# A change to a kernel

A Trainium2 kernel in raw Bass. Each change is traced through the code before it is run; then its result is given, and at the end why.

## The inputs

From the reference program:

~~~python
kernel_name = 'mk_gnn_resnorm_d4_gnn_r32_20a787'
~~~

The reference program's inputs, by name, type and shape:

~~~text
x: float32 [6250, 64]
src: int32 [100000]
dst: int32 [100000]
edge_attr_32: float32 [100000, 32]
edge_type_2: int32 [100000]
L0_gnn_relation_emb: float32 [2, 64]
L0_gnn_att_w: float32 [128, 1]
L0_gnn_att_b: float32 [1]
L0_gnn_W_w: float32 [64, 64]
L0_gnn_W_b: float32 [64]
L1_gnn_W_std: float32 [64, 64]
L1_gnn_a_src_std: float32 [64]
L1_gnn_a_dst_std: float32 [64]
L1_gnn_b_std: float32 [64]
L1_gnn_W_skip: float32 [128, 64]
L1_gnn_a_src_skip: float32 [64]
L1_gnn_a_dst_skip: float32 [64]
L1_gnn_b_skip: float32 [64]
L2_gnn_Wq: float32 [64, 64]
L2_gnn_bq: float32 [64]
L2_gnn_Wk: float32 [64, 64]
L2_gnn_bk: float32 [64]
L2_gnn_Wf: float32 [64, 64]
L2_gnn_bf: float32 [64]
L3_gnn_Wq: float32 [3, 64, 64]
L3_gnn_Wk: float32 [3, 64, 64]
L3_gnn_Wv: float32 [3, 64, 64]
L3_gnn_Wo: float32 [3, 64, 64]
L3_gnn_We: float32 [3, 32, 4]
L3_gnn_Wem: float32 [3, 160, 32]
L3_gnn_bem: float32 [3, 32]
L3_gnn_gn: float32 [3, 64]
L3_gnn_bn: float32 [3, 64]
L3_gnn_ge: float32 [3, 32]
L3_gnn_be: float32 [3, 32]
~~~

## The kernel

This version passes the check below. Parts that the changes do not touch are left out, as marked.

~~~python
from contextlib import ExitStack, contextmanager
import math
import numpy as np
import concourse.bass as bass
from concourse import mybir
F32 = mybir.dt.float32
I32 = mybir.dt.int32
BF16 = mybir.dt.bfloat16
ALU = mybir.AluOpType
ACT = mybir.ActivationFunctionType
AX = mybir.AxisListType
P = 128
N, E, D, DE, NH = 6250, 100000, 64, 32, 4
C = -(-N // P)
NP = P * C
K = 28
CHUNKS = 28
KT = K * CHUNKS
EP = P * KT
LOOPS = CHUNKS // 2
BIG = 1.0e30
REP = 4
# ... lines 23 to 70 left out
    def signals(self, names, pairs="", prefix=""):
# ... lines 72 to 74 left out
    def sbuf(self, name, shape, dtype=F32):
        return self.ctx.enter_context(scratch(self.nc, name, shape, dtype))
# ... lines 77 to 84 left out
def phase(nc):
    with ExitStack() as ctx:
# ... lines 87 to 89 left out
        with nc.Block(no_gpsimd_drain=True) as block:
            @block.gpsimd
            def _(gp):
                gp.dma_reset()
                for first, last in runs(h.num for h in s.sems):
                    gp.sem_clear(range(first, last + 1))
# ... lines 96 to 99 left out
def edge_rows(dram):
    return dram[0:EP, :].rearrange("(p k) w -> p k w", p=P)
def edge_rows_after(dram, n):
    return dram[n:EP + n, :].rearrange("(p k) w -> p k w", p=P)
def offset(ap):
    return bass.IndirectOffsetOnAxis(ap=ap, axis=0)
def bc(ap, n):
    return ap.unsqueeze(len(ap.shape)).to_broadcast([*ap.shape, n])
def mid(ap, n):
    return ap.unsqueeze(1).to_broadcast([ap.shape[0], n, ap.shape[1]])
def flat(ap):
    return ap.rearrange("p a b -> p (a b)")
# ... lines 112 to 118 left out
    return (work, later), (halves, dict(pairs=[P, 2, K, P]))
def start(nc, g, a):
    with phase(nc) as ph:
        tables, hots = start_tiles()
        work, later = ph.shared("work", *tables)
        halves, pairs = ph.shared("hots", *hots)
        later.update(pairs)
        later["b_rows"] = ph.sbuf("b_rows", [P, 2, K, D])[:]
        banks = ph.psum("banks", [P, 8, 512])[:]
        ph.now = ph.block(drained=False)
        ready = prepare(nc, g, a, ph, banks, work, halves, later["b_rows"])
# ... lines 130 to 136 stand in the diff
    lo_f, hi_f, work = (x[:, 0:KT] for x in (lo_f, hi_f, work))
    lo_hot, hi_hot, iota_w = (halves[n].bitcast(BF16) for n in "lo_hot hi_hot iota_w".split())
    iota_i = ph.sbuf("iota_i", [P, P], I32)
# ... lines 140 to 146 left out
    zeros = ph.sbuf("zeros", [P, 1568])
    empty = ph.sbuf("empty", [1, 72])
    count = ph.sbuf("count", [P, C])
    nonempty = ph.sbuf("nonempty", [P, C])
    sums = ph.sbuf("sums", [P, 4, C])
# ... lines 152 to 160 stand in the diff
    def _(sp):
        sp.dma_start(dst_i, a["dst_ext"]).then_inc(s["dst_loaded"], 16)
        sp.dma_start(src_i, a["src_pad"]).then_inc(s["loaded"], 16)
        sp.dma_start(typ_i, a["type_pad"]).then_inc(s["loaded"], 16)
        sp.dma_start(g.x[:], node_rows(a["x_pad"])).then_inc(s["loaded"], 16)
        sp.dma_start(gat_wT[:], a["gat_wT"]).then_inc(s["loaded"], 16)
        sp.dma_start(gat_a[:], a["gat_a"]).then_inc(s["loaded"], 16)
        sp.dma_start(g.gat_w[:, 0, 0:D], a["gat_w_skip"]).then_inc(s["loaded"], 16)
# ... lines 169 to 174 stand in the diff
        act.dma_start(g.d_b64[0:EP, :].rearrange("(p k) w -> p (k w)", p=P).rearrange("p (r x) -> p r x", x=1568),
                      mid(zeros[:], KT * D // 1568)).then_inc(s["b_zeroed"], 16)
        for r in range(REP):
            act.dma_start(g.d_acc[r][0:2 * NP, :].rearrange("(p k) w -> p (k w)", p=P)
                          .rearrange("p (r x) -> p r x", x=1568),
                          mid(zeros[:], 2 * C * D // 1568)).then_inc(s["acc_zeroed"], 16)
            act.dma_start(g.d_acc[r][2 * NP:, :], zeros[:, 0:D]).then_inc(s["acc_zeroed"], 16)
        act.dma_start(g.d_b1[0:EP, :].rearrange("(p k) w -> p (k w)", p=P), zeros[:, 0:KT]).then_inc(s["zeroed"], 16)
        n = 1
        for d in (g.d_b1, g.d_b64, g.d_b96):
            act.dma_start(d[EP:EP + 2 * K, :], zeros[0:2 * K, 0:d.shape[1]]).then_inc(s["zeroed"], 16)
            n += 1
        for d in (g.d_e66, g.d_e72):
            w = d.shape[1]
            act.dma_start(d[EP + 1:, :], zeros[:, 0:w]).then_inc(s["zeroed"], 16)
# ... lines 190 to 195 left out
    def _(gp):
# ... lines 197 to 202 left out
        for k in range(K):
            gp.indirect_dma_start(b_rows[:, 0, k, :], None, g.d_x[:, :],
                                  offset(dst_i[:, 1 + k:2 + k])).then_inc(s["first_rows"], 16)
        gp.wait_ge(s["first_rows"], 16 * K)
    @block.vector
    def _(v):
        link = Link(v, s["dve_link"])
# ... lines 210 to 212 left out
        nc.vector.memset(zeros[:], 0.0).then_inc(s["zeros_set"], 1)
# ... lines 214 to 224 left out
        with v.Fori(0, LOOPS) as t:
            for b in range(2):
                cols = bass.ds((2 * t + b) * K, K)
                v.wait_ge(s["onehot_used"][b], t + 1)
                nc.vector.tensor_tensor(lo_hot[:, b], iota_w[:], mid(lo_b[:, cols], P), ALU.is_equal)
                nc.vector.tensor_tensor(hi_hot[:, b], iota_w[:, 0:C, :], mid(hi_b[:, cols], C),
                                        ALU.is_equal).then_inc(s["onehot_ready"][b], 1)
# ... lines 232 to 242 left out
        nc.vector.tensor_copy(sums[:, 0], count[:]).then_inc(s["ready"], 1)
# ... lines 244 to 255 left out
        nc.vector.tensor_copy(g.idx_first[:], sums[:, 3]).then_inc(s["firsts_ready"], 1)
# ... lines 257 to 260 left out
        def table_row(out, ids, lo, lo_f, hi_f):
            link(nc.vector.tensor_scalar(lo, ids, P - 1, None, ALU.bitwise_and))
            link(nc.vector.tensor_tensor(hi_f, ids, lo, ALU.subtract))
            link(nc.vector.tensor_scalar(lo_f, lo, float(C), None, ALU.mult))
            link(nc.vector.scalar_tensor_tensor(out, hi_f, 1.0 / P, lo_f, ALU.mult, ALU.add))
        v.wait_ge(s["loaded"], 16 * LOADS)
# ... lines 267 to 281 stand in the diff
        link(nc.vector.tensor_scalar(g.cut[:], g.same[:, 0:KT], -1.0, BIG, ALU.add, ALU.mult))
        link(nc.vector.tensor_tensor(work[:], dst_f[:, 2:KT + 2], dst_f[:, 1:KT + 1], ALU.is_equal))
        link(nc.vector.scalar_tensor_tensor(work[:], work[:], 4.0 * EP, kpos[:], ALU.mult, ALU.add))
        link(nc.vector.tensor_reduce(bnd[:, 0:1], work[:], AX.X, ALU.min))
# ... lines 286 to 288 left out
        link(nc.vector.tensor_tensor(bnd[:, 3:4], bnd[:, 0:1], bnd[:, 2:3], ALU.subtract))
# ... lines 290 to 293 left out
        nc.vector.tensor_scalar(bnd[:, 5:6], bnd[:, 4:5], -1.0, BIG, ALU.add, ALU.mult).then_inc(s["ready"], 1)
# ... lines 295 to 299 left out
    def _(pe):
        for b in range(2):
            pe.sem_inc(s["onehot_used"][b], 1)
        pe.wait_ge(s["dve_link"], 1)
        nc.tensor.matmul(ps_hist[:, 0:C], zero_hot[:], zero_hot[:, 0:C], start=True, stop=False)
        with pe.Fori(0, LOOPS) as t:
            for b in range(2):
                pe.wait_ge(s["onehot_ready"][b], t + 1)
                for k in range(K):
                    mm = nc.tensor.matmul(ps_hist[:, 0:C], lo_hot[:, b, :, k], hi_hot[:, b, :, k],
                                          start=False, stop=False)
                mm.then_inc(s["onehot_used"][b], 1)
        nc.tensor.matmul(ps_hist[:, 0:C], zero_hot[:], zero_hot[:, 0:C],
                         start=False, stop=True).then_inc(s["hist_done"], 1)
# ... lines 314 to 319 stand in the diff
                         start=True, stop=True)
        nc.tensor.matmul(ps_w[:, 0:2], gat_wT[:, 0:2 * D], gat_a[:, 0:2], start=True, stop=True)
# ... lines 322 to 324 left out
def layer0_edges(nc, g, a, ph, banks, tiles, ready):
    BANK = 8
    SG = [(k, min(k + BANK, K)) for k in range(0, K, BANK)]
    KG = [(k, k + 4) for k in range(0, K, 4)]
    SG_BANKS = len(SG)
# ... lines 330 to 333 left out
    b_rows, pairs, earlier, sums = (tiles[n] for n in "b_rows pairs earlier sums".split())
    b_f = ph.sbuf("b_f", [P, 2, D, K])
    key_f = ph.sbuf("key_f", [P, 2, K])
# ... lines 337 to 345 left out
    dot = ph.sbuf("dot", [P, C])
    prime = ph.sbuf("prime", [1, 2 * REP])
    ps_key, ps_sum, ps_same = (banks[:, 0], banks[:, 1]), banks[:, 2:2 + SG_BANKS], (banks[:, 6], banks[:, 7])
# ... lines 349 to 353 left out
    def _(sp):
        sp.dma_start(relw[:], a["rel_rows"].partition_broadcast(P)).then_inc(s["loaded"], 16)
        sp.dma_start(att_b[:], a["att_b"].partition_broadcast(P)).then_inc(s["loaded"], 16)
        sp.wait_ge(s["x_spread"], 16 * C)
        with sp.Fori(0, LOOPS) as t:
            for b in range(2):
                cols = bass.ds((2 * t + b) * K, K)
# ... lines 361 to 363 left out
    def _(v):
# ... lines 365 to 382 left out
        with v.Fori(0, LOOPS) as t:
            for b in range(2):
                chunk = 2 * t + b
                link = Link(v, s["dve_link"], chunk * LINKS)
                cols = bass.ds(chunk * K, K)
# ... lines 388 to 397 left out
                first = b_f[:, b, :, 0]
                link(nc.vector.scalar_tensor_tensor(first, g.seed[:, 0:D], g.same[:, bass.ds(chunk * K, 1)], first,
                                                    ALU.mult, ALU.add))
                for f0, f1 in SPREAD:
                    part = flat(b_f[:, b, f0:f1, :])
# ... lines 403 to 419 left out
                nc.vector.tensor_copy(idx[:, b], idx_f[:]).then_inc(s["idx_ready"][b], 1)
                assert link.n == LINKS, link.n
    @block.tensor
    def _(pe):
        for b in range(2):
            pe.sem_inc(s["pairs_used"][b], 1)
        with pe.Fori(0, LOOPS) as t:
            for b in range(2):
                chunk = 2 * t + b
                pe.wait_ge(s["keys_f"], chunk + 1)
                for i, (k0, k1) in enumerate(KG):
                    if i >= 2:
                        pe.wait_ge(s["pairs_ready"], len(KG) * chunk + i - 1)
                    for k in range(k0, k1):
                        mm = nc.tensor.matmul(ps_key[i % 2][:, (k - k0) * P:(k - k0 + 1) * P],
# ... lines 435 to 440 left out
                for i, (k0, k1) in enumerate(SG):
                    for k in range(k0, k1):
                        mm = nc.tensor.matmul(ps_sum[:, i, (k - k0) * D:(k - k0 + 1) * D],
# ... lines 444 to 448 left out
        act.sem_inc(s["b_turned"], 1)
# ... lines 450 to 470 left out
    def _(gp):
# ... lines 472 to 475 left out
        gp.wait_ge(ready["firsts_ready"], 1)
        gp.wait_ge(ready["loaded"], 16 * 7)
# ... lines 478 to 480 left out
        gp.wait_ge(ready["acc_zeroed"], 16 * 2 * REP)
        with gp.Fori(0, LOOPS) as t:
            for b in range(2):
                chunk = 2 * t + b
                gp.wait_ge(s["idx_ready"][b], t + 1)
                gp.wait_ge(s["sums_copied"], chunk + 2)
                for k in range(K):
# ... lines 488 to 492 left out
                    gp.sem_inc(s["pool_steps"], 1)
                    gp.indirect_dma_start(g.d_acc[r][:, :], offset(idx[:, b, k:k + 1]), sums[:, b, k, :], None,
                                          compute_op=ALU.add).then_inc(added[b][r], 16)
        for r in range(REP):
            for b in range(2):
                gp.wait_ge(added[b][r], 16 * (PER * LOOPS + 1))
        gp.wait_ge(s["x_spread"], 16 * C)
NG = 7
GC = C // NG
GROUPS = [(j * GC, (j + 1) * GC) for j in range(NG)]
COLS = {"gat": 4}
PICKED = max(COLS.values())
SETS = 7
SET = C // SETS
assert SETS * SET == C
def edge_tiles(kind, update=False, clear=None, **_):
    X = COLS.get(kind, 0)
    H = NH if kind == "multi" else 1
    R = D + 2 * H
    TW = {"gat": D + 2, "dot": 2 * D, "multi": 2 * D + DE if update else 2 * D}[kind]
    BW = {"gat": 1, "dot": D, "multi": D + DE if update else D}[kind]
    EW = DE if kind == "multi" else 1
    tiles = dict(b_rows=[P, K, BW], b_f=[P, 2, BW, K], values=[P, 2, R, K], state=[P, 2, K, R],
                 prod=[P, K, D if kind != "gat" else 1], e_rows=[P, 2, K, EW],
# ... lines 517 to 523 stand in the diff
    FZ = D + H
    R = FZ + H
    table = {"gat": g.d_t66, "dot": g.d_t128, "multi": g.d_t160 if update else g.d_t128}[kind]
    TW = table.shape[1]
    v0 = TW - D if kind != "gat" else 0
    k0 = TW - 2 * D
    spread = {"gat": g.d_b1, "dot": g.d_b64, "multi": g.d_b96 if update else g.d_b64}[kind]
    BW = spread.shape[1]
    seed0 = D + 1 if kind == "gat" else 0
    states = g.d_e72 if kind == "multi" else g.d_e66
    multi = kind == "multi"
# ... lines 535 to 549 left out
    LINES = [(k, k + K // 4) for k in range(0, K, K // 4)]
    X = COLS.get(kind, 0)
    KG = K - X
# ... lines 553 to 560 stand in the diff
    idx = ph.sbuf("idx", [P, 2, K], I32)
    given = ph.sbuf("given", [P, FZ])
    maxima = ph.sbuf("maxima", [P, H, K + 1])
# ... lines 564 to 566 left out
    stat = ph.sbuf("stat", [P, 2, K])
    w_em = ph.sbuf("w_em", [P, P if update else 1])
    w_e = ph.sbuf("w_e", [P, 16])
# ... lines 570 to 582 stand in the diff
    weights = ps_w[:, 0:H * K].rearrange("p (h k) -> p h k", k=K)
    keep_z = ps_w[:, H * K:2 * H * K].rearrange("p (h k) -> p h k", k=K)
    keep = flat(ps_keep)[:, 0:(H * FR if multi else FR) * K].rearrange("p (f k) -> p f k", k=K)
    def e_columns(b, q):
        return e_rows[:, b, 4 * q:4 * q + 4, :].rearrange("p k f -> p (k f)")
    block = ph.now
    def pairs(eng, body):
        with eng.Fori(0, LOOPS - 1 if X else LOOPS) as t:
            for b in range(2):
                body(t, b, True)
# ... lines 593 to 598 stand in the diff
            sp.dma_start(w_e[:], a["w_e"]).then_inc(s["loaded"], 16)
# ... lines 600 to 605 stand in the diff
        for c in range(2):
# ... lines 607 to 628 stand in the diff
        if update:
            sp.wait_ge(s["e_stored"][0], 16 * (LOOPS + 1))
            sp.dma_start(e_rows[:, 0], edge_rows(g.d_edge)[:, 0:K, :]).then_inc(s["e_loaded"][0], 16)
    @block.gpsimd
    def _(gp):
        def gather(t, b, columns):
            gp.wait_ge(s["rows_used"][b], t + 1)
            gp.wait_ge(s["idx_ready"][b], t + 1)
            gp.sem_inc(s["pool_steps"], 1)
            for k in range(columns):
                gp.indirect_dma_start(rows[:, b, k, :], None, table[:, :],
                                      offset(idx[:, b, k:k + 1])).then_inc(s["gathered"][b], 16)
# ... lines 641 to 646 left out
        gp.wait_ge(ready["spread_done"], 16 * C)
        gp.wait_ge(ready["seeded"], 16)
        gp.wait_ge(s["gathered"][0], 16 * (KG * LOOPS + X))
        gp.wait_ge(s["gathered"][1], 16 * KG * LOOPS)
    @block.scalar
    def _(act):
        def turn_e(n):
            for half, (q0, q1) in enumerate(HALVES):
                act.wait_ge(s["e_turned"], 2 * n + half + 1)
                nc.scalar.copy(flat(e_T[:, q0:q1, :]), ps_eT[:, 0:(q1 - q0) * P]).then_inc(s["e_copied"], 1)
        def widen_mask(start):
            nc.scalar.copy(same_w[:, :, 1:], mid(g.same[:, bass.ds(start + 1, K - 1)], MR)).then_inc(s["mask_ready"], 1)
        def turn_b(chunk, b):
            act.wait_ge(s["b_loaded"], 16 * (chunk + 1))
            nc.scalar.copy(b_f[:, b], b_rows[:].rearrange("p k f -> p f k")).then_inc(s["b_turned"], 1)
        for b in range(2):
# ... lines 663 to 675 stand in the diff
            turn_b(b, b)
        if update:
            turn_e(0)
        def one(t, b, more):
            chunk = 2 * t + b
            cols = bass.ds(chunk * K, K)
            act.wait_ge(s["spread_done"], (PARTS + 1) * (chunk + 1))
            widen_mask((chunk + 1) * K)
            if multi and not update:
                turn_e(chunk)
            if update:
                act.wait_ge(s["pre_ready"], chunk + 1)
                nc.scalar.activation(flat(pre[:]), flat(pre[:]), ACT.Gelu_apprx_tanh).then_inc(s["gelu_done"], 1)
                act.wait_ge(s["centred"], chunk + 1)
                nc.scalar.activation(flat(sq[:]), flat(pre[:]), ACT.Square).then_inc(s["squared"], 1)
                act.wait_ge(s["var_ready"], chunk + 1)
                nc.scalar.activation(stat[:, 1], stat[:, 1], ACT.Sqrt).then_inc(s["rooted"], 1)
                turn_e(2 * chunk + 1)
                act.wait_ge(s["e_ready"][b], t + 1)
                act.dma_start(edge_rows(g.d_edge)[:, cols, :], e_rows[:, b]).then_inc(s["e_stored"][b], 16)
            act.wait_ge(s["logits_done"], chunk + 1)
            nc.scalar.activation(weights, factors[:, 1], ACT.Exp)
            if multi:
                nc.scalar.activation(keep_z[:, :, 1:], factors[:, 0, :, 1:], ACT.Exp)
            nc.scalar.activation(first_f[:], factors[:, 0, :, 0], ACT.Exp).then_inc(s["exps_done"], 1)
            for h in range(H):
                wide = nc.scalar.activation(keep[:, h * FR:(h + 1) * FR, 1:], mid(factors[:, 0, h, 1:], FR), ACT.Exp)
            wide.then_inc(s["factors_wide"], 1)
            if update:
                turn_e(2 * chunk + 2)
            act.wait_ge(s["spread_done"], (PARTS + 1) * (chunk + 1) + 1)
            turn_b(chunk + 2, b)
            act.wait_ge(s["stored"][b], 16 * (t + 1))
            act.wait_ge(s["states_done"], chunk + 1)
            nc.scalar.copy(state[:, b], values[:, b].rearrange("p f k -> p k f")).then_inc(s["states_turned"], 1)
            act.wait_ge(s["states_turned"], chunk + 3)
            act.dma_start(edge_rows(states)[:, cols, :], state[:, b]).then_inc(s["stored"][b], 16)
        pairs(act, one)
        for b in range(2):
            act.wait_ge(s["stored"][b], 16 * (LOOPS + 1))
            if update:
# ... lines 717 to 744 stand in the diff
        def turn(n, b):
            for half, (q0, q1) in enumerate(HALVES):
                if half:
                    pe.wait_ge(s["e_copied"], 2 * n + 1)
                for q in range(q0, q1):
                    mm = nc.tensor.transpose(ps_eT[:, (q - q0) * P:(q - q0 + 1) * P],
                                             e_columns(b, q), g.ident[:])
                mm.then_inc(s["e_turned"], 1)
        def old_product(chunk, b, round_, again=True):
            pe.wait_ge(s["e_loaded"][b], 16 * (round_ + 1))
# ... lines 755 to 757 left out
            for q in range(G4):
                if q % 4 == 0:
                    pe.wait_ge(s["e_copied"], 4 * chunk + q // 4 + 1)
                mm = nc.tensor.matmul(ps_em[:, q // 4, (q % 4) * P:(q % 4 + 1) * P], e_T[:, q, :],
                                      w_em[:], start=True, stop=True)
            mm.then_inc(s["e_product"], 1)
        if update:
            old_product(0, 0, 0, False)
        with pe.Fori(0, LOOPS) as t:
            for b in range(2):
                chunk = 2 * t + b
                if update:
                    pe.wait_ge(s["e_product"], chunk + 1)
                    pe.wait_ge(s["e_ready"][b], t + 1)
                    turn(2 * chunk + 1, b)
                else:
                    pe.wait_ge(s["e_loaded"][b], 16 * (t + 1))
                    turn(chunk, b)
                pe.wait_ge(s["we_read"], chunk + 1)
                for q in range(G4):
                    if q % 4 == 0:
                        pe.wait_ge(s["e_copied"], 2 * (turns * chunk + turns - 1) + q // 4 + 1)
                    mm = nc.tensor.matmul(ps_we[:, q * 16:(q + 1) * 16], e_T[:, q, :], w_e[:],
                                          start=True, stop=True)
                mm.then_inc(s["we_product"], 1)
                if update:
                    old_product(chunk + 1, 1 - b, t + b)
    LINKS = {"gat": 6, "dot": 7, "multi": 13 if update else 6}[kind] + (2 if X else 0)
    @block.vector
    def _(v):
        for b in range(2):
            nc.vector.tensor_copy(idx[:, b], g.src[:, b * K:b * K + K]).then_inc(s["idx_ready"][b], 1)
# ... lines 790 to 806 stand in the diff
            nc.vector.memset(zeros[:], 0.0).then_inc(s["zeros_set"], 1)
        nc.vector.memset(maxima[:], -BIG)
        nc.vector.memset(values[:, 1], 0.0)
        nc.vector.memset(keep[:, :, 0:1], 0.0)
        if multi:
            nc.vector.memset(keep_z[:, :, 0:1], 0.0)
        nc.vector.memset(same_w[:, :, 0:1], 0.0).then_inc(s["state_init"], 1)
        for b in range(2):
            v.sem_inc(s["states_turned"], 1)
        v.sem_inc(s["we_read"], 1)
# ... lines 817 to 819 left out
        def spread_part(chunk, b, start, i, before):
            if i == 0:
                v.wait_ge(s["b_turned"], chunk + 1)
                first = b_f[:, b, :, 0]
                nc.vector.scalar_tensor_tensor(first, before, g.same[:, bass.ds(start, 1)], first,
                                               ALU.mult, ALU.add).then_inc(s["spread_done"], 1)
                v.wait_ge(s["spread_done"], (PARTS + 1) * chunk + 1)
                v.wait_ge(s["mask_ready"], chunk + 1)
# ... lines 828 to 842 stand in the diff
            G, B, V = rows[:, b], b_f[:, b].rearrange("p f k -> p k f"), values[:, b]
            cut_c = g.cut[:, bass.ds(chunk * K, K)]
            def spread_next(i):
# ... lines 846 to 856 stand in the diff
                    last = nc.vector.tensor_tensor(pre[:, q0:q1], G[:, q0:q1, 0:DE], B[:, q0:q1, D:D + DE], ALU.add)
                    if i == 1:
# ... lines 859 to 861 left out
                nc.vector.tensor_tensor(flat(pre[:]), flat(pre[:]),
# ... lines 863 to 885 left out
                nc.vector.tensor_tensor(e[:, H2:], pre[:, H2:], mid(gs[:, 1], K - H2), ALU.add).then_inc(s["e_ready"][b], 1)
# ... lines 887 to 913 left out
            nc.vector.tensor_tensor(factors[:, 0], factors[:, 0], maxima[:, :, 1:], ALU.subtract).then_inc(s["logits_done"], 1)
# ... lines 915 to 923 left out
            nc.vector.tensor_tensor(V[:, 0:D, :].rearrange("p (h d) k -> p h d k", h=H),
                                    G[:, :, v0:v0 + D].rearrange("p k (h d) -> p h d k", h=H),
                                    weights.unsqueeze(2).to_broadcast([P, H, HF, K]),
                                    ALU.mult).then_inc(s["rows_used"][b], 1)
# ... lines 928 to 932 left out
            v.wait_ge(s["rows_used"][b], t + 2)
            link(nc.vector.tensor_tensor(V[:, 0:FZ, 0], V[:, 0:FZ, 0], given[:], ALU.add))
            v.wait_ge(s["factors_wide"], chunk + 1)
            if multi:
                nc.vector.tensor_tensor_scan(flat(V[:, D:FZ, :]), flat(keep_z), flat(V[:, D:FZ, :]), 0.0,
                                             ALU.mult, ALU.add)
            for f0, f1, m in SCANS:
                last = nc.vector.tensor_tensor_scan(flat(V[:, f0:f1, :]), flat(keep[:, m:m + f1 - f0, :]),
                                                    flat(V[:, f0:f1, :]), 0.0, ALU.mult, ALU.add)
            last.then_inc(s["states_done"], 1)
            v.wait_ge(s["states_done"], chunk + 1)
# ... lines 944 to 956 stand in the diff
        v.wait_ge(s["tail_saved"], 1)
PART_BUFS = 4
TURNS = ((0, 4), (4, GC))
assert C == NG * GC and GC <= 8
def node_tiles(kind, width=D, extra=False, w_o=None, out_w=0, out=None, **_):
    R = D + 2 * (NH if kind == "multi" else 1)
    summing = kind == "sum"
    tiles = dict(agg=[P, C, D], part=[P, PART_BUFS if summing else 1, 2, REP, GC * D if summing else 1],
# ... lines 965 to 970 left out
def nodes(nc, g, ph, banks, turned, tiles, kind, rows=None, bias=None, gelu=False, renew=False, w_o=None, h_norm=None, copy=None,
          store=None,
          width=D, weights=None, from_sbuf=False, extra=False, out_w=0, out=None, tables=(),
          spread=None, seed=None):
    H = NH if kind == "multi" else 1
    FZ = D + H
    R = FZ + H
    states = g.d_e72 if kind == "multi" else g.d_e66
    gat, multi, summing = kind == "gat", kind == "multi", kind == "sum"
# ... lines 980 to 992 left out
    place = {o: i for i, o in enumerate(order)}
    per = 512 // out_w if out_w else GC
    pieces = [(k, min(k + per, GC)) for k in range(0, GC, per)]
    NB = len(pieces)
    kin = width + (1 if extra else 0)
    groups = GROUPS
    loads = [x for x in (w_o, h_norm, bias, None if from_sbuf else weights) if x is not None]
# ... lines 1000 to 1004 left out
    agg, part, st, own, tmp = (tiles[n] for n in "agg part st own tmp".split())
# ... lines 1006 to 1024 left out
    ps_tails, ps_turn, ps_mix, ps_out = banks[:, 0], (banks[:, 1], banks[:, 2]), banks[:, 3], banks[:, 4:4 + NB]
# ... lines 1026 to 1048 left out
        for j, (c0, c1) in enumerate(groups if store is not None else ()):
# ... lines 1050 to 1053 left out
        for j, (c0, c1) in enumerate(groups if out_w else ()):
# ... lines 1055 to 1064 left out
    def _(v):
        link = Link(v, s["dve_link"])
# ... lines 1067 to 1099 left out
        def finish(j):
            cols = slice(*groups[j])
# ... lines 1102 to 1139 left out
        def normalise(j, n=0):
            cols = slice(*groups[j])
# ... lines 1142 to 1183 left out
    def _(act):
# ... lines 1185 to 1189 left out
        def functions(j):
            cols = slice(*groups[j])
# ... lines 1192 to 1226 left out
    def _(pe):
# ... lines 1228 to 1238 left out
        for p, (step, j) in enumerate(order):
            src, src_T, w = turned_rows(step, j)
            ready = "summed" if step == "mix" else "normed" if norm else "gelu_done"
            pe.wait_ge(s[ready], j + 1)
            for i, (k0, k1) in enumerate(TURNS):
                if p:
                    pe.wait_ge(s["turn_copied"], 2 * p - 1 + i)
                for k in range(k0, k1):
                    mm = nc.tensor.transpose(ps_turn[i][0:w, (k - k0) * P:(k - k0 + 1) * P],
# ... lines 1248 to 1250 left out
            if step == "mix":
# ... lines 1252 to 1255 left out
                for k in range(GC):
                    mm = nc.tensor.matmul(ps_mix[:, k * D:(k + 1) * D], agg_T[:, j % 2, k, :], w_o_sb[:],
                                          start=True, stop=True)
                mm.then_inc(s["mixed"], 1)
            else:
                for n, (k0, k1) in enumerate(pieces):
                    if j:
                        pe.wait_ge(s["result_copied"], NB * (j - 1) + n + 1)
                    for k in range(k0, k1):
                        mm = nc.tensor.matmul(ps_out[:, n, (k - k0) * out_w:(k - k0 + 1) * out_w],
# ... lines 1266 to 1269 left out
    def _(gp):
# ... lines 1271 to 1278 left out
        for j, (c0, c1) in enumerate(groups if not summing else ()):
# ... lines 1280 to 1282 left out
        if out_w:
            d, f0, f1 = spread
            for j, (c0, c1) in enumerate(groups):
                gp.wait_ge(s["result_copied"], NB * (j + 1))
# ... lines 1287 to 1292 left out
    return dict(s, copied=NB * NG)
def layer(nc, g, node, edge=None):
    with phase(nc) as ph:
        turned, rows = ph.shared("turned", *[f for f, _ in (node_tiles(**node), edge_tiles(**edge) if edge else ({}, {}))])
        wide, chunk = ph.shared("wide", *[f for _, f in (node_tiles(**node), edge_tiles(**edge) if edge else ({}, {}))])
        banks = ph.psum("banks", [P, 8, 512])[:]
        ph.now = ph.block()
        ready = nodes(nc, g, ph, banks, turned, wide, **node)
# ... lines 1301 to 1304 left out
def build(nc, a, out):
    g = Graph()
    with ExitStack() as ctx:
        def sb(name, shape, dt=F32):
            return ctx.enter_context(nc.sbuf_tensor(name, shape, dt))
        def dram(name, shape, dt=F32):
            return nc.dram_tensor(name, shape, dt, kind="Internal").ap()
        g.x, g.h = sb("x", [P, C, D]), sb("h", [P, C, D])
        g.ident, g.ones, g.iota = sb("ident", [P, P]), sb("ones", [P, P]), sb("iota", [P, P])
        g.before, g.after = sb("before", [P, P]), sb("after", [P, P])
        g.pcol = sb("pcol", [P, 1])
        g.row = sb("row", [P, C])
# ... lines 1317 to 1323 stand in the diff
        g.idx_first, g.idx_last = sb("idx_first", [P, C], I32), sb("idx_last", [P, C], I32)
        g.seed, g.tail = sb("seed", [P, 96]), sb("tail", [P, 72])
        g.gat_w = sb("gat_w", [P, 2, D + 2])
        g.d_x = a["x_pad"]
        g.d_acc = [dram(f"d_acc{r}", [ACC_ROWS, D]) for r in range(REP)]
        g.d_b1, g.d_b64, g.d_b96 = (dram(f"d_b{w}", [B_ROWS, w]) for w in (1, 64, 96))
        g.d_e66, g.d_e72 = (dram(f"d_e{w}", [E_ROWS, w]) for w in (66, 72))
# ... lines 1331 to 1336 stand in the diff
        with scratch(nc, "proj", [P, C, D + 2]) as proj:
            g.proj = proj
            gat = dict(out=proj, out_w=D + 2, from_sbuf=True, tables=[(g.d_t66, 0, D + 2)],
                       spread=(g.d_b1, D + 1, D + 2), seed=(g.d_t66, D + 2))
            std = dict(gat, weights=g.gat_w[0:D, 1, :])
            layer(nc, g, dict(kind="sum", rows=g.x, w_o=a["l0_w"], **std), dict(kind="gat"))
            with nc.Fori(0, 3):
                layer(nc, g, dict(kind="gat", rows=g.h, bias=a["b_std"], gelu=True, **std), dict(kind="gat"))
# ... lines 1345 to 1347 left out
            layer(nc, g, dict(kind="gat", rows=g.x, bias=a["b_skip"], renew=True, weights=a["l2_w"], extra=True,
                              out_w=3 * D, tables=[(g.d_t128, 0, 2 * D), (g.d_q64, 2 * D, 3 * D)],
                              spread=(g.d_b64, 2 * D, 3 * D), seed=(g.d_q64, D)), dict(kind="dot", a=a))
        layer(nc, g, dict(kind="dot", rows=g.x, copy=g.h, weights=a["l3_w0"], extra=True, out_w=192,
                          tables=[(g.d_t128, 0, 128), (g.d_q64, 128, 192)], spread=(g.d_b64, 128, 192),
                          seed=(g.d_q64, D)), dict(kind="multi", a=w_edges(0)))
        with nc.Fori(0, 2) as i:
            layer(nc, g, dict(kind="multi", rows=g.h, w_o=a["w_o"][i], h_norm=a["h_norm"][i], weights=a["l3_w"][i + 1],
                              extra=True, out_w=256, tables=[(g.d_t160, 0, 160), (g.d_q96, 160, 256)],
                              spread=(g.d_b96, 160, 256), seed=(g.d_q96, 96)),
                  dict(kind="multi", a=w_edges(i + 1), update=True))
        layer(nc, g, dict(kind="multi", w_o=a["w_o"][2], h_norm=a["h_norm"][2], store=out))
# ... lines 1360 to 1421 left out
~~~

## The check

Each version is built for the chip and then run in the instruction-level simulator with its race detector on. The run must end, and the outputs must be finite and agree with the reference within bounds. A version can fail by a data race, a semaphore race, a deadlock, NaN or inf, wrong values, a read of memory that it has not written, or a refusal by the build. The simulator fills memory that was never written with NaN and refuses most reads of bytes that still belong to an earlier tile. The race detector takes semaphore waits and drains, with what follows from them, as order. Queue order serves between TensorE's matmuls and transposes, except in the row-tile case below; on another engine it does not order a compute instruction's write after an earlier compute instruction's read, whatever the distance. It also counts as data races, when nothing orders them, two engines on one PSUM bank and 32-partition quadrant, reads included; two matmuls from different row tiles of one tiling mode into one bank and quadrant; and two Pool instructions in which different Q7 cores both read or both write the same 16 partitions, the cores being counted from each operand's start partition. A wait on an engine's compute instruction covers its earlier compute instructions. Most reads of SBUF or PSUM bytes last written under another tensor's name are refused, padding included.

## Change 1, to the kernel above

~~~diff
--- before.py
+++ after.py
@@ -130,7 +130,7 @@
         layer0_edges(nc, g, a, ph, banks, later, ready)
 def prepare(nc, g, a, ph, banks, tiles, halves, b_rows):
     s = ph.signals("dst_loaded loaded hist_done dve_link pool_link pe_done zeros_set zeroed b_zeroed acc_zeroed ready "
-                   "first_rows firsts_ready", "onehot_ready onehot_used", prefix="start_")
+                   "first_rows firsts_ready keys_set keys_turned keys_stored", "onehot_ready onehot_used", prefix="start_")
     dst_i, lo_i, src_i, typ_i, kpos = (tiles[n].bitcast(I32) for n in "dst_i lo_i src_i typ_i kpos".split())
     dst_f, lo_f, hi_f, work = (tiles[n] for n in "dst_f lo_f hi_f work".split())
     lo_i, src_i, typ_i, kpos = (x[:, 0:KT] for x in (lo_i, src_i, typ_i, kpos))
@@ -152,9 +152,12 @@
     bnd = ph.sbuf("bnd", [P, 8])
     set_i = ph.sbuf("set_i", [P, CHUNKS, PICKED], I32)
     set_f = ph.sbuf("set_f", [P, CHUNKS, PICKED])
+    set_row = ph.sbuf("set_row", [P, CHUNKS + 1, PICKED])
+    turned_keys = ph.sbuf("turned_keys", [(CHUNKS + 1) * PICKED, P])
     gat_wT = ph.sbuf("gat_wT", [D, D + 2 * D])
     gat_a = ph.sbuf("gat_a", [D, 4])
     ps_hist, ps_cum, ps_tot, ps_w = (banks[:, i] for i in range(2, 6))
+    ps_turn = ps_cum[0:(CHUNKS + 1) * PICKED, 128:256]
     block = ph.now
     LOADS = 7
     @block.sync
@@ -169,6 +172,9 @@
         sp.dma_start(g.gat_w[0:D, 1, 0:D], a["gat_w_std"]).then_inc(s["loaded"], 16)
         sp.wait_ge(s["dst_loaded"], 16)
         sp.wait_ge(s["loaded"], 16 * LOADS)
+        sp.wait_ge(s["keys_set"], 2)
+        sp.dma_start(g.d_key.rearrange("(r p) -> r p", p=P), turned_keys[:]).then_inc(s["keys_stored"], 16)
+        sp.wait_ge(s["keys_stored"], 16)
     @block.scalar
     def _(act):
         act.wait_ge(s["zeros_set"], 1)
@@ -267,15 +273,19 @@
         table_row(g.src[:, 0:KT], src_i[:], lo_i[:], lo_f[:], hi_f[:])
         link(nc.vector.memset(g.src[:, KT:], 0))
         link(nc.vector.memset(g.in_set[:], 0.0))
-        link(nc.vector.memset(g.set_row[:], 0.0))
+        link(nc.vector.memset(set_row[:, CHUNKS:, :], 0.0))
         columns = hi_f.rearrange("p (c k) -> p c k", k=K)[:, :, K - PICKED:]
         link(nc.vector.tensor_scalar(set_i[:], columns, 37.0 / P, None, ALU.mult))
         link(nc.vector.tensor_scalar(set_i[:], set_i[:], 8, None, ALU.logical_shift_right))
         link(nc.vector.tensor_scalar(set_f[:], set_i[:], float(SET), None, ALU.mult))
         link(nc.vector.scalar_tensor_tensor(g.in_set[:, 0:CHUNKS, :], columns, 1.0 / P, set_f[:],
                                             ALU.mult, ALU.subtract))
-        link(nc.vector.tensor_tensor(g.set_row[:, 0:CHUNKS, :], set_f[:],
-                                     lo_f.rearrange("p (c k) -> p c k", k=K)[:, :, K - PICKED:], ALU.add))
+        nc.vector.tensor_tensor(set_row[:, 0:CHUNKS, :], set_f[:],
+                                lo_f.rearrange("p (c k) -> p c k", k=K)[:, :, K - PICKED:],
+                                ALU.add).then_inc(s["keys_set"], 1)
+        v.wait_ge(s["keys_set"], 1)
+        v.wait_ge(s["keys_turned"], 1)
+        nc.vector.tensor_copy(turned_keys[:], ps_turn).then_inc(s["keys_set"], 1)
         table_row(g.dst0[:], dst_i[:, 1:2], lo_i[:, 0:1], lo_f[:, 0:1], hi_f[:, 0:1])
         link(nc.vector.scalar_tensor_tensor(g.key[:], typ_i[:], float(NP), g.src[:, 0:KT], ALU.mult, ALU.add))
         link(nc.vector.tensor_copy(g.row[:], row_i[:]))
@@ -314,6 +324,8 @@
         pe.wait_ge(s["ready"], 1)
         nc.tensor.matmul(ps_cum[:, 0:C], g.before[:], sums[:, 0], start=True, stop=True)
         nc.tensor.matmul(ps_tot[:, 0:C], g.ones[:], sums[:, 0], start=True, stop=True).then_inc(s["pe_done"], 1)
+        pe.wait_ge(s["keys_set"], 1)
+        nc.tensor.transpose(ps_turn, flat(set_row[:]), g.ident[:]).then_inc(s["keys_turned"], 1)
         pe.wait_ge(s["loaded"], 16 * LOADS)
         pe.wait_ge(s["ready"], 2)
         nc.tensor.matmul(ps_tot[0:68, 128:256], bnd[:, 5:6].to_broadcast([P, 68]), g.ident[:],
@@ -517,7 +529,7 @@
                  e_T=[P, K // 4 if kind == "multi" else 1, P], pre=[P, K, EW], sq=[P, K, EW],
                  zeros=[P, K if clear is not None else 1, 96])
     if X:
-        tiles.update(hot=[P, X, SETS, P // 2], split=[P, 3, C, TW // 2], found=[P, X, SET, TW])
+        tiles.update(hot=[P, 2, X, SETS, P], keys=[P, 2, X, P], found=[P, X, SET, TW])
     return dict(rows=[P, 2, K, TW]), tiles
 def edges(nc, g, ph, banks, rows, tiles, ready, kind, a=None, update=False, clear=None):
     H = NH if kind == "multi" else 1
@@ -553,8 +565,8 @@
     s = ph.signals("pool_steps sp_steps we_read state_init dve_link logits_done exps_done loaded e_turned e_copied "
                    "e_product we_product pre_ready gelu_done centred squared var_ready rooted tail_saved "
                    "b_loaded b_turned spread_done mask_ready factors_wide states_done states_turned zeros_set "
-                   "split_hi split_rest split_mid split_done keys keys_turned hot_made cols_done cols_taken",
-                   "idx_ready e_loaded gathered rows_used stored e_ready e_stored", "edge_")
+                   "hot_made cols_done cols_taken first_copied",
+                   "idx_ready e_loaded gathered rows_used stored e_ready e_stored keys_loaded", "edge_")
     rows = rows["rows"]
     b_rows, b_f, values, state, prod, e_rows, e_T, pre, sq, zeros = (
         tiles[n] for n in "b_rows b_f values state prod e_rows e_T pre sq zeros".split())
@@ -570,13 +582,11 @@
     gs = ph.sbuf("gs", [P, 2, DE])
     prime = ph.sbuf("prime", [1, 4])
     if X:
-        key_f = ph.sbuf("key_f", [P, X])
         member = ph.sbuf("member", [P, X, SET])
-        hot, split, found = tiles["hot"].bitcast(BF16), tiles["split"].bitcast(BF16), tiles["found"]
+        hot, keys, found = tiles["hot"], tiles["keys"], tiles["found"]
         first_rows = g.row.rearrange("p (s c) -> p s c", c=SET)[:, :, 0]
-        rest = flat(tiles["state"].rearrange("p b k r -> p (b k) r"))[:, 0:C * TW].rearrange("p (c w) -> p c w", w=TW)
-        ps_key = banks[:, 0, 0:X * P].rearrange("p (x e) -> p x e", e=P)
-        ps_col = banks[:, 1:1 + X, 0:SET * TW]
+        ps_first = banks[:, 0, 0:SETS]
+        ps_cols = [banks[:, 1 + i, 0:SET * TW] for i in range(X)]
     ps_eT, ps_em, ps_we, ps_same, ps_w, ps_keep = (
         banks[:, 0], banks[:, 1:3], banks[:, 3], banks[:, 5, 256:] if X else banks[:, 4], banks[:, 5], banks[:, 6:8])
     same_w = ps_same[:, 0:MR * K].rearrange("p (f k) -> p f k", k=K)
@@ -593,6 +603,8 @@
         if X:
             for b in range(2):
                 body(LOOPS - 1, b, False)
+    def chunk_keys(n):
+        return g.d_key[bass.ds(n * X * P, X * P)].partition_broadcast(P)
     @block.sync
     def _(sp):
         if multi:
@@ -600,6 +612,8 @@
             if update:
                 sp.dma_start(w_em[:], a["w_em"]).then_inc(s["loaded"], 16)
                 sp.dma_start(gs[:], a["e_norm"].partition_broadcast(P)).then_inc(s["loaded"], 16)
+        for n in range(1, 3 if X else 1):
+            sp.dma_start(keys[:, n % 2], chunk_keys(n)).then_inc(s["keys_loaded"][n % 2], 16)
         if clear is not None:
             sp.wait_ge(s["zeros_set"], 1)
         sp.wait_ge(ready["spread_done"], 16 * C)
@@ -607,22 +621,26 @@
             if c:
                 sp.wait_ge(s["b_turned"], c)
             sp.dma_start(b_rows[:], edge_rows(spread)[:, c * K:c * K + K, :]).then_inc(s["b_loaded"], 16)
-        with sp.Fori(0, LOOPS) as t:
-            for b in range(2):
-                chunk = 2 * t + b
-                cols = bass.ds(chunk * K, K)
-                if multi:
-                    if update:
-                        sp.wait_ge(s["e_stored"][b], 16 * (t + 1))
-                    sp.sem_inc(s["sp_steps"], 1)
-                    sp.dma_start(e_rows[:, b], edge_rows(g.d_edge)[:, cols, :]).then_inc(s["e_loaded"][b], 16)
-                sp.wait_ge(s["b_turned"], chunk + 2)
-                sp.dma_start(b_rows[:], edge_rows_after(spread, 2 * K)[:, cols, :]).then_inc(s["b_loaded"], 16)
-                if clear is not None:
-                    sp.dma_start(edge_rows(clear)[:, cols, :], zeros[:]).then_inc(s["e_stored"][b], 16)
-                if kind == "dot":
-                    sp.dma_start(edge_rows(g.d_edge)[:, cols, :],
-                                 edge_rows(a["edge_pad"])[:, cols, :]).then_inc(s["e_stored"][b], 16)
+        def one(t, b, more):
+            chunk = 2 * t + b
+            cols = bass.ds(chunk * K, K)
+            if multi:
+                if update:
+                    sp.wait_ge(s["e_stored"][b], 16 * (t + 1))
+                sp.sem_inc(s["sp_steps"], 1)
+                sp.dma_start(e_rows[:, b], edge_rows(g.d_edge)[:, cols, :]).then_inc(s["e_loaded"][b], 16)
+            sp.wait_ge(s["b_turned"], chunk + 2)
+            sp.dma_start(b_rows[:], edge_rows_after(spread, 2 * K)[:, cols, :]).then_inc(s["b_loaded"], 16)
+            if X and more:
+                sp.sem_inc(s["sp_steps"], 1)
+                sp.wait_ge(s["hot_made"], X * (chunk + 1))
+                sp.dma_start(keys[:, 1 - b], chunk_keys(chunk + 3)).then_inc(s["keys_loaded"][1 - b], 16)
+            if clear is not None:
+                sp.dma_start(edge_rows(clear)[:, cols, :], zeros[:]).then_inc(s["e_stored"][b], 16)
+            if kind == "dot":
+                sp.dma_start(edge_rows(g.d_edge)[:, cols, :],
+                             edge_rows(a["edge_pad"])[:, cols, :]).then_inc(s["e_stored"][b], 16)
+        pairs(sp, one)
         if kind == "dot" or clear is not None:
             for b in range(2):
                 sp.wait_ge(s["e_stored"][b], 16 * LOOPS)
@@ -663,13 +681,6 @@
             act.dma_start(prime[0:1, b:b + 1], g.d_x[0:1, 0:1]).then_inc(s["stored"][b], 16)
             if update:
                 act.dma_start(prime[0:1, 2 + b:3 + b], g.d_x[0:1, 0:1]).then_inc(s["e_stored"][b], 16)
-        if X:
-            act.wait_ge(ready["result_copied"], ready["copied"])
-            for c0, c1 in GROUPS:
-                nc.scalar.copy(split[:, 0, c0:c1, :], g.proj[:, c0:c1, 0:TW]).then_inc(s["split_hi"], 1)
-            for j, (c0, c1) in enumerate(GROUPS):
-                act.wait_ge(s["split_rest"], j + 1)
-                nc.scalar.copy(split[:, 1, c0:c1, :], rest[:, c0:c1, :]).then_inc(s["split_mid"], 1)
         act.wait_ge(s["state_init"], 1)
         widen_mask(0)
         for b in range(2):
@@ -717,28 +728,22 @@
                 act.wait_ge(s["e_stored"][b], 16 * (LOOPS + 1))
     @block.tensor
     def _(pe):
-        def columns(n):
-            pe.wait_ge(s["keys"], n)
-            pe.wait_ge(s["hot_made"], X * (n - 1) + 1)
+        def columns(n, place, first=False):
             for i in range(X):
-                mm = nc.tensor.matmul(ps_key[:, i, :], key_f[:, i:i + 1].to_broadcast([P, P]), g.ident[:],
-                                      start=True, stop=True)
-            mm.then_inc(s["keys_turned"], 1)
-            pe.wait_ge(s["cols_taken"], n)
-            for i in range(X):
-                pe.wait_ge(s["hot_made"], X * (n - 1) + i + 2)
+                if not first:
+                    pe.wait_ge(s["cols_taken"], X * (n - 2) + i + 1)
+                pe.wait_ge(s["hot_made"], X * (n - 1) + i + 1)
                 for j in range(SETS):
-                    for part in range(3):
-                        mm = nc.tensor.matmul(ps_col[:, i, :], hot[:, i, j, :],
-                                              flat(split[:, part, j * SET:(j + 1) * SET, :]),
-                                              start=j == 0 and part == 0, stop=j == SETS - 1 and part == 2)
+                    mm = nc.tensor.matmul(ps_cols[i], hot[:, place, i, j, :],
+                                          flat(g.proj[:, j * SET:(j + 1) * SET, :]),
+                                          start=j == 0, stop=j == SETS - 1)
                 mm.then_inc(s["cols_done"], 1)
         if X:
-            pe.wait_ge(s["split_done"], len(GROUPS))
-            columns(1)
+            pe.wait_ge(ready["result_copied"], ready["copied"])
+            columns(1, 1, True)
             with pe.Fori(0, LOOPS - 1) as t:
                 for b in range(2):
-                    columns(2 * t + b + 2)
+                    columns(2 * t + b + 2, b)
         if not multi:
             return
         pe.wait_ge(s["loaded"], 16 * (3 if update else 1))
@@ -790,17 +795,8 @@
         for b in range(2):
             v.sem_inc(s["rows_used"][b], 1)
         if X:
-            v.sem_inc(s["cols_taken"], 1)
-            v.sem_inc(s["hot_made"], 1)
-            nc.vector.tensor_copy(key_f[:], g.set_row[:, 1, :]).then_inc(s["keys"], 1)
-            for j, (c0, c1) in enumerate(GROUPS):
-                v.wait_ge(s["split_hi"], j + 1)
-                nc.vector.tensor_tensor(rest[:, c0:c1, :], g.proj[:, c0:c1, 0:TW], split[:, 0, c0:c1, :],
-                                        ALU.subtract).then_inc(s["split_rest"], 1)
-            for j, (c0, c1) in enumerate(GROUPS):
-                v.wait_ge(s["split_mid"], j + 1)
-                nc.vector.tensor_tensor(split[:, 2, c0:c1, :], rest[:, c0:c1, :], split[:, 1, c0:c1, :],
-                                        ALU.subtract).then_inc(s["split_done"], 1)
+            nc.vector.tensor_copy(ps_first, first_rows).then_inc(s["first_copied"], 1)
+            v.wait_ge(s["first_copied"], 1)
         v.wait_ge(ready["spread_done"], 16 * C)
         v.wait_ge(ready["seeded"], 16)
         if clear is not None:
@@ -828,15 +824,16 @@
             part = flat(b_f[:, b, i * PW:(i + 1) * PW, :])
             mask = ps_same[:, 0:PW * K]
             nc.vector.tensor_tensor_scan(part, mask, part, 0.0, ALU.mult, ALU.add).then_inc(s["spread_done"], 1)
-        def one_hots(n):
-            v.wait_ge(s["keys_turned"], n)
+        def one_hots(place, loads):
+            v.wait_ge(s["keys_loaded"][place], 16 * loads)
             for i in range(X):
-                nc.vector.tensor_tensor(hot[:, i], mid(ps_key[:, i, :], SETS), bc(first_rows, P),
+                nc.vector.tensor_tensor(hot[:, place, i], mid(keys[:, place, i, :], SETS), bc(ps_first, P),
                                         ALU.is_equal).then_inc(s["hot_made"], 1)
         for i in range(PARTS):
             spread_part(0, 0, 0, i, g.seed[:, seed0:seed0 + BW])
         if X:
-            one_hots(1)
+            one_hots(1, 1)
+            one_hots(0, 1)
         def one(t, b, more):
             chunk = 2 * t + b
             link = Link(v, s["dve_link"], chunk * LINKS)
@@ -846,11 +843,7 @@
                 spread_part(chunk + 1, 1 - b, (chunk + 1) * K, i, b_f[:, b, :, K - 1])
             v.wait_ge(s["spread_done"], (PARTS + 1) * (chunk + 1))
             v.wait_ge(s["gathered"][b], 16 * (KG * (t + 1) + (X if b == 0 else 0)))
-            if X:
-                v.wait_ge(s["cols_taken"], chunk + 1)
             nc.vector.tensor_copy(idx[:, b], g.src[:, bass.ds((chunk + 2) * K, K)]).then_inc(s["idx_ready"][b], 1)
-            if X and more:
-                nc.vector.tensor_copy(key_f[:], g.set_row[:, chunk + 2, :]).then_inc(s["keys"], 1)
             if update:
                 e = e_rows[:, b]
                 for i, (q0, q1) in enumerate(LINES):
@@ -944,13 +937,15 @@
             if X and (more or b == 0):
                 link(nc.vector.tensor_tensor(member[:], mid(g.iota[:, 0:SET], X), bc(g.in_set[:, chunk + 1, :], SET),
                                              ALU.is_equal))
-                v.wait_ge(s["cols_done"], X * (chunk + 1))
-                link(nc.vector.tensor_tensor(found[:], ps_col.rearrange("p x (c w) -> p x c w", w=TW), bc(member[:], TW),
-                                             ALU.mult))
-                nc.vector.tensor_reduce(rows[:, 1 - b, KG:K, :], found.rearrange("p x c w -> p x w c"), AX.X,
-                                        ALU.add).then_inc(s["cols_taken"], 1)
+                for i in range(X):
+                    v.wait_ge(s["cols_done"], X * chunk + i + 1)
+                    nc.vector.tensor_tensor(found[:, i], ps_cols[i].rearrange("p (c w) -> p c w", w=TW),
+                                            bc(member[:, i], TW), ALU.mult).then_inc(s["cols_taken"], 1)
+                v.wait_ge(s["cols_taken"], X * (chunk + 1))
+                link(nc.vector.tensor_reduce(rows[:, 1 - b, KG:K, :], found.rearrange("p x c w -> p x w c"), AX.X,
+                                             ALU.add))
             if X and more:
-                one_hots(chunk + 2)
+                one_hots(1 - b, t + 2)
             assert link.n == LINKS or not more, (kind, update, link.n)
         pairs(v, one)
         nc.vector.tensor_copy(g.tail[:, 0:R], values[:, 1, :, K - 1]).then_inc(s["tail_saved"], 1)
@@ -1317,7 +1312,7 @@
         g.same, g.cut = sb("same", [P, KT + 2 * K]), sb("cut", [P, KT])
         g.src = sb("src", [P, KT + 2 * K], I32)
         g.key = sb("key", [P, KT])
-        g.in_set, g.set_row = sb("in_set", [P, CHUNKS + 2, PICKED]), sb("set_row", [P, CHUNKS + 2, PICKED])
+        g.in_set = sb("in_set", [P, CHUNKS + 2, PICKED])
         g.attention = sb("attention", [P, 2, C])
         g.pass_cut = sb("pass_cut", [68, P])
         g.dst0, g.idx_join = sb("dst0", [P, 1], I32), sb("idx_join", [P, 1], I32)
@@ -1331,6 +1326,7 @@
         g.d_t66, g.d_t128, g.d_t160 = (dram(f"d_t{w}", [NP, w]) for w in (66, 128, 160))
         g.d_q64, g.d_q96 = dram("d_q64", [NP, 64]), dram("d_q96", [NP, 96])
         g.d_edge = dram("d_edge", [EP, DE])
+        g.d_key = dram("d_key", [(CHUNKS + 1) * PICKED * P])
         start(nc, g, a)
         def w_edges(i):
             return {k: a[k][i] for k in ("w_e", "w_em", "e_norm")}
~~~

### Trace

1. Hunks in order.
 - Start signals gain `keys_set`, `keys_turned`, `keys_stored`.
 - `prepare` gains `set_row` [128,29,4], `turned_keys` [116,128], and `ps_turn` in bank 3, columns 128:256.
 - SP stores `turned_keys` to `g.d_key`.
 - DVE fills `set_row`, waits, and copies `ps_turn` out. PE adds one transpose.
 - Edge tiles: `hot` becomes fp32 and double, `keys` [128,2,4,128] is new, `split` goes.
 - Edge signals lose the split and key-turn names, and gain `first_copied` and the pair `keys_loaded`.
 - `ps_first` is bank 0, `ps_cols` banks 1 to 4.
 - SP loads `keys`, and its loop now goes through `pairs`.
 - ACT's split copies go. PE `columns` multiplies fp32 `g.proj`.
 - DVE: `ps_first` copy, `one_hots(place, loads)`, a wait on `cols_taken` removed, `found` made per i.
 - `g.set_row` removed, `g.d_key` of 29*4*128 = 14848 words added.

2. Start phase shapes. `flat(set_row[:])` is [128,116] and `ps_turn` is [116,128], so the transpose against the 128x128 identity fits. The output is fp32, 512 bytes inside bank 3. Rows 0..27 come from the `tensor_tensor`, row 28 from the linked memset. All bytes are written.

3. Can the transpose collide with DVE on bank 3? `ps_cum[:, 0:C]` is finished before `pe_done`. The code between `ready` 1 and `firsts_ready` is left out, but any DVE read there precedes the instruction that raises `keys_set` to 1, and PE waits for that. DVE reads `ps_turn` only after `keys_turned` 1. PE then writes banks 4 and 5, and both also wait for `ready` 2, which comes later on DVE. No overlap. The producer of `g.ident` is not printed; if DVE makes it before the table rows, the same wait covers it.

4. Cycle in the start phase? SP issues all seven loads and then waits `keys_set` 2. DVE needs `loaded` (SP, already issued) and `keys_turned` (PE, after `keys_set` 1). PE's earlier wait `ready` 1 is met before that. No cycle. `table_row(g.dst0...)` rewrites `lo_f[:, 0:1]`, which `set_row`'s instruction read; `v.wait_ge(s["keys_set"], 1)` stands between. SP waits `keys_stored` 16, so `d_key` has landed before a later phase reads it. One link fewer is used here; any wait with a larger `dve_link` constant is in unprinted lines.

5. Layout. `d_key[(4n+i)*128+e]` = `set_row[e,n,i]` = 7*set + 49*lo. `first_rows[q,s]` is `g.row` at column 7s. The new `hot[q,s,e]` matches where q is lo and s is the set, provided `g.row` is 49q+c as the earlier key scheme used it. The matmul gives each edge its seven columns of 66: 462 words, under 512. `g.proj` is exactly 66 wide, so dropping `0:TW` changes nothing. Both operands are fp32, and multiplying by one or zero adds no visible error.

6. `one_hots` operands: `keys` in SBUF, `ps_first` in PSUM, output SBUF. The PSUM page allows a VectorE instruction at most one tensor input from PSUM, and here there is one. `ps_first` is written as fp32 by `tensor_copy`, with `v.wait_ge(s["first_copied"], 1)` before use. Does anyone else touch bank 0 in a gat edge phase? `ps_eT` is used only for multi, since PE returns at `if not multi`. In `nodes` bank 0 is `ps_tails`; its readers are left out, but tails feed the early aggregation, ahead of the last DVE work.

7. First trips. Prime: chunk 1 to slot 1, chunk 2 to slot 0. DVE: `one_hots(1,1)` gives `hot_made` 4, `one_hots(0,1)` gives 8. PE `columns(1,1,True)` waits 1..4 and raises `cols_done` to 4.
 - Trip 0: SP waits `hot_made` 4 and loads chunk 3 into slot 1. DVE waits `cols_done` 1..4, raises `cols_taken` to 4, reduces, then `one_hots(1,2)` waits `keys_loaded[1]` 32. Its overwritten `hot` slot 1 was read by `columns(1)`, finished at `cols_done` 4.
 - Trip 1: SP waits 8 and loads chunk 4 into slot 0. DVE waits `cols_done` 5..8, then `one_hots(0,2)`. PE had `columns(2)` at place 0.

8. Middle trip 10 (t=5, b=0): SP waits 44, which DVE reached at the end of trip 8 (8+36). It loads chunk 13 into slot 1. DVE waits `cols_done` 41..44 for chunk 11, then `one_hots(1,7)`: slot 1 has one priming load plus six, 7*16. PE `columns(12)` at place 0 waits `cols_taken` 41..44 and `hot_made` 45..48. Agreement throughout.

9. Last trips. Trip 25: SP reads chunk 28, words 14336..14847, exactly the end. DVE `one_hots(0,14)` waits 224; slot 0 received 1+13 = 14 loads, so none is left in flight. PE ends with n=27, `cols_done` 108. Trip 26 has `more` false and b 0 and waits 105..108. Trip 27 skips. The DVE and SP tails match.

10. Can two increments meet one `keys_loaded` wait? The next load on a slot is issued only after `hot_made` shows the previous `one_hots` on it, which follows the DVE wait. Clean. Bank reuse: PE enters bank 1+i only after `cols_taken` X*(n-2)+i+1, and DVE reads it after its own `cols_done`, when PE is on another bank.

11. DVE neighbours. The four `found[:, i]` writes are disjoint; `v.wait_ge(s["cols_taken"], X * (chunk + 1))` precedes the reduce, and the reduce is linked, so the next chunk's `found`, `member` and row reads follow it. Links: member and reduce, two as before, so `LINKS` 8 holds. The removed wait before `idx` protected the reduce, which the link now covers.

12. Early write into shared tiles: SP loads `keys` before any edge wait, and `keys` lies in storage shared with `nodes`. Does something order it? If nodes and edges share one block, only SP's own node stream does. SP's loop `enumerate(groups if out_w else ())` must send tables from `proj`, hence wait for the copied results; its body is left out. The last result copy lies behind the aggregation and transposes that use the shared tiles. The printed lines show no violation, but this is the thinnest point. PE's own start is guarded by `ready["result_copied"]`, and DVE's tile writes by `ready["spread_done"]`.

13. The `keys` DMA has destination [128,4,128] and source [128,512] with equal counts; the Trainium skill does not say that shapes must match. Both sides are contiguous per partition. Space: the gat wide tiles without `clear` total about 71 KB, below the sum node tiles, whose `part` and `agg` alone take about 70 KB before `own`, `st` and `tmp`, and below multi with update. Growth is likely harmless.

14. Weighing: every count, slot and bank closes. The riskiest access is the unguarded priming load of `keys`, covered only through SP's node loop over `result_copied`. The DMA shape is second. The forecast is a pass.

Verdict before the run: it passes the check (chance of passing: 73 in 100).

### Result

The version passed the check.

## Why change 1 passed

A near version failed with a semaphore race:

~~~text
SemaphoreRace: DVE (I-3209) waits for semaphore $210 edge_keys_loaded >= 48, which can be met by SP (I-2414) (incremented it to 48) and also by SP (I-2435) (incremented it to 64): on hardware the wait may pass after either.
~~~

From that version to this one:

~~~diff
--- before.py
+++ after.py
@@ -566,6 +566,6 @@
                    "e_product we_product pre_ready gelu_done centred squared var_ready rooted tail_saved "
                    "b_loaded b_turned spread_done mask_ready factors_wide states_done states_turned zeros_set "
-                   "keys_loaded hot_made cols_done cols_taken first_copied",
-                   "idx_ready e_loaded gathered rows_used stored e_ready e_stored", "edge_")
+                   "hot_made cols_done cols_taken first_copied",
+                   "idx_ready e_loaded gathered rows_used stored e_ready e_stored keys_loaded", "edge_")
     rows = rows["rows"]
     b_rows, b_f, values, state, prod, e_rows, e_T, pre, sq, zeros = (
@@ -614,5 +614,5 @@
                 sp.dma_start(gs[:], a["e_norm"].partition_broadcast(P)).then_inc(s["loaded"], 16)
         for n in range(1, 3 if X else 1):
-            sp.dma_start(keys[:, n % 2], chunk_keys(n)).then_inc(s["keys_loaded"], 16)
+            sp.dma_start(keys[:, n % 2], chunk_keys(n)).then_inc(s["keys_loaded"][n % 2], 16)
         if clear is not None:
             sp.wait_ge(s["zeros_set"], 1)
@@ -635,5 +635,5 @@
                 sp.sem_inc(s["sp_steps"], 1)
                 sp.wait_ge(s["hot_made"], X * (chunk + 1))
-                sp.dma_start(keys[:, 1 - b], chunk_keys(chunk + 3)).then_inc(s["keys_loaded"], 16)
+                sp.dma_start(keys[:, 1 - b], chunk_keys(chunk + 3)).then_inc(s["keys_loaded"][1 - b], 16)
             if clear is not None:
                 sp.dma_start(edge_rows(clear)[:, cols, :], zeros[:]).then_inc(s["e_stored"][b], 16)
@@ -825,6 +825,6 @@
             mask = ps_same[:, 0:PW * K]
             nc.vector.tensor_tensor_scan(part, mask, part, 0.0, ALU.mult, ALU.add).then_inc(s["spread_done"], 1)
-        def one_hots(n, place):
-            v.wait_ge(s["keys_loaded"], 16 * n)
+        def one_hots(place, loads):
+            v.wait_ge(s["keys_loaded"][place], 16 * loads)
             for i in range(X):
                 nc.vector.tensor_tensor(hot[:, place, i], mid(keys[:, place, i, :], SETS), bc(ps_first, P),
@@ -834,5 +834,5 @@
         if X:
             one_hots(1, 1)
-            one_hots(2, 0)
+            one_hots(0, 1)
         def one(t, b, more):
             chunk = 2 * t + b
@@ -946,5 +946,5 @@
                                              ALU.add))
             if X and more:
-                one_hots(chunk + 3, 1 - b)
+                one_hots(1 - b, t + 2)
             assert link.n == LINKS or not more, (kind, update, link.n)
         pairs(v, one)
~~~

The easiest place to break was the pair of `keys` loads that can be in flight together. Priming already raises `hot_made` to 8. SP's waits `X * (chunk + 1)` in trips 0 and 1 ask for 4 and 8, so the loads of chunks 3 and 4 can both be issued before DVE waits for chunk 3.

The near version counted both on one `keys_loaded`. Priming made 32, chunk 3 made 48 and chunk 4 made 64. DVE's wait for chunk 3, `16 * n` = 48, is the printed `edge_keys_loaded >= 48`. The message names increments to 48 and 64. By these counts they are likely the loads of chunks 3 and 4.

Here the increment goes to `s["keys_loaded"][1 - b]` and DVE waits on `s["keys_loaded"][place]` for `16 * loads`. Chunk 3 takes slot 1 to 32. The next load of slot 1, chunk 5, needs `hot_made` 12, which only `one_hots(1, 2)` reaches, after its wait for 32. Each wait therefore has at most its own load outstanding on its semaphore.

The message gives the rule for the check. The DMA skill page gives the chip's side: two DMAs in flight on one semaphore can fill each other's count, so it asks for one semaphore per in-flight slot.

The trace in hindsight. The forecast was right. Step 10 decided it: the next load on a slot follows the `hot_made` of the previous `one_hots` on that slot, which follows DVE's wait. It did not say that the two slots' loads overlap, which is why the pair is needed. Steps 7 to 9 recount correctly: 44 = 8 + 36, 7 loads on slot 1, 14 loads (224) on slot 0, words 14336 to 14847, and `cols_done` 108.

One reason in step 4 is false: `set_row`'s instruction reads `lo_f` only at the last `PICKED` columns of each chunk (24 to 27 of 28), so it never read `lo_f[:, 0:1]`, and the rewrite by `table_row(g.dst0...)` is no hazard to it. Step 2's "rows 0..27" and "row 28" hold only as chunk entries of `set_row`; in the transposed tile they are rows 0 to 111 and 112 to 115. Neither slip touches the verdict.

Step 5 assumed the layout of `g.row`. Steps 3, 4, 6 and 12 leaned on left-out lines: the maker of `g.ident`, larger `dve_link` waits, the `ps_tails` readers and SP's node loop. The pass settles, for the check, step 12's priming load and step 13's DMA shape. It settles neither on the chip.

To carry over. When a change prefetches by DMA into two slots, work out from the issuer's waits how many loads can be in flight at once. If both slots' loads can be, check that each slot has its own semaphore, unless every wait counts both loads, and that a slot's next load follows the consumer's wait for its previous one.
